# Start-up rework: column matrices built with a TensorE broadcast and a ScalarE base, and first-block row weights shared between GpSimd and VectorE

A Trainium2 kernel in raw Bass, reviewed for correctness before it was run.

## The reference

~~~python
import numpy as np
import jax
import jax.numpy as jnp
def _softmax(x, axis=-1):
    return jax.nn.softmax(x, axis=axis)
def _gelu(x):
    return jax.nn.gelu(x, approximate=True)
def _silu(x):
    return jax.nn.silu(x)
def _sigmoid(x):
    return jax.nn.sigmoid(x)
def _layernorm(x, axis=-1, eps=1e-05):
    m = jnp.mean(x, axis=axis, keepdims=True)
    v = jnp.var(x, axis=axis, keepdims=True)
    return (x - m) / jnp.sqrt(v + eps)
def _scatter_add(tgt, idx, src, axis=0):
    return tgt.at[idx].add(src)
def _segment_sum(src, seg, n):
    return jax.ops.segment_sum(src, seg, n)
kernel_name = 'mk_conv_seq_d2_conv_nchw16_r2_a29974'
def setup_inputs(seed: int=0):
    np.random.seed(seed)
    _w = jnp.asarray
    def _rec_inputs():
        import jax
        import jax.numpy as jnp
        _gk = jax.random.key(seed)
        x = -7.109e-05 + 0.9999 * jax.random.normal(jax.random.fold_in(_gk, 1), (1, 16, 1024, 1024), jnp.float32)
        return x
    x = _rec_inputs()
    def _L0_conv_setup():
        import jax, jax.numpy as jnp
        import numpy as np
        B, H, T, S = (1, 16, 1024, 1024)
        G, I = (1, 2)
        M = H // G
        key = jax.random.key(seed)
        ks = jax.random.split(key, 8)
        scale = 0.02
        return {'inputs': jax.random.normal(ks[0], (B, H, T, S), dtype=jnp.float32), 'w': jax.random.normal(ks[1], (G, M, M), dtype=jnp.float32) * scale, 'qw1': jax.random.normal(ks[2], (B, T, G, I, M), dtype=jnp.float32) * scale, 'qw2': jax.random.normal(ks[3], (B, T, G, I, M), dtype=jnp.float32) * scale, 'kw1': jax.random.normal(ks[4], (B, S, G, I, M), dtype=jnp.float32) * scale, 'kw2': jax.random.normal(ks[5], (B, S, G, I, M), dtype=jnp.float32) * scale, 'qdd': jax.random.normal(ks[6], (B, T, G, M), dtype=jnp.float32) * scale, 'kdd': jax.random.normal(ks[7], (B, S, G, M), dtype=jnp.float32) * scale}
    _L0_conv_all = _L0_conv_setup()
    _L0_conv_in = {k: v for k, v in _L0_conv_all.items() if k in ('w', 'qw1', 'qw2', 'kw1', 'kw2', 'qdd', 'kdd')}
    del _L0_conv_all
    def _L1_conv_setup():
        import jax, jax.numpy as jnp
        import numpy as np
        B, H, T, S = (1, 16, 1024, 1024)
        G, I = (1, 2)
        M = H // G
        key = jax.random.key(seed)
        ks = jax.random.split(key, 8)
        scale = 0.02
        return {'inputs': jax.random.normal(ks[0], (B, H, T, S), dtype=jnp.float32), 'w': jax.random.normal(ks[1], (G, M, M), dtype=jnp.float32) * scale, 'qw1': jax.random.normal(ks[2], (B, T, G, I, M), dtype=jnp.float32) * scale, 'qw2': jax.random.normal(ks[3], (B, T, G, I, M), dtype=jnp.float32) * scale, 'kw1': jax.random.normal(ks[4], (B, S, G, I, M), dtype=jnp.float32) * scale, 'kw2': jax.random.normal(ks[5], (B, S, G, I, M), dtype=jnp.float32) * scale, 'qdd': jax.random.normal(ks[6], (B, T, G, M), dtype=jnp.float32) * scale, 'kdd': jax.random.normal(ks[7], (B, S, G, M), dtype=jnp.float32) * scale}
    _L1_conv_all = _L1_conv_setup()
    _L1_conv_in = {k: v for k, v in _L1_conv_all.items() if k in ('w', 'qw1', 'qw2', 'kw1', 'kw2', 'qdd', 'kdd')}
    del _L1_conv_all
    return {'x': x, 'L0_conv_w': _L0_conv_in['w'], 'L0_conv_qw1': _L0_conv_in['qw1'], 'L0_conv_qw2': _L0_conv_in['qw2'], 'L0_conv_kw1': _L0_conv_in['kw1'], 'L0_conv_kw2': _L0_conv_in['kw2'], 'L0_conv_qdd': _L0_conv_in['qdd'], 'L0_conv_kdd': _L0_conv_in['kdd'], 'L1_conv_w': _L1_conv_in['w'], 'L1_conv_qw1': _L1_conv_in['qw1'], 'L1_conv_qw2': _L1_conv_in['qw2'], 'L1_conv_kw1': _L1_conv_in['kw1'], 'L1_conv_kw2': _L1_conv_in['kw2'], 'L1_conv_qdd': _L1_conv_in['qdd'], 'L1_conv_kdd': _L1_conv_in['kdd']}
def reference(x, L0_conv_w, L0_conv_qw1, L0_conv_qw2, L0_conv_kw1, L0_conv_kw2, L0_conv_qdd, L0_conv_kdd, L1_conv_w, L1_conv_qw1, L1_conv_qw2, L1_conv_kw1, L1_conv_kw2, L1_conv_qdd, L1_conv_kdd):
    import jax
    import jax.numpy as jnp
    def _L0_conv_ref(inputs, w, qw1, qw2, kw1, kw2, qdd, kdd):
        import jax, jax.numpy as jnp
        import numpy as np
        B, H, T, S = (1, 16, 1024, 1024)
        G, I = (1, 2)
        M = H // G
        b, h, t, s = inputs.shape
        x = inputs.reshape(b, G, h // G, t, s)
        wI = w + jnp.eye(w.shape[-1], dtype=w.dtype)
        ret = jnp.einsum('BGMTS,GMN->BGNTS', x, wI)
        hq = jnp.einsum('BGMTS,BTGIM->BGITS', x, qw1)
        ret = ret + jnp.einsum('BGITS,BTGIM->BGMTS', hq, qw2)
        hk = jnp.einsum('BGMTS,BSGIM->BGITS', x, kw1)
        ret = ret + jnp.einsum('BGITS,BSGIM->BGMTS', hk, kw2)
        ret = ret + x * qdd.transpose(0, 2, 3, 1)[:, :, :, :, None]
        ret = ret + x * kdd.transpose(0, 2, 3, 1)[:, :, :, None, :]
        return ret.reshape(b, h, t, s)
    def _L1_conv_ref(inputs, w, qw1, qw2, kw1, kw2, qdd, kdd):
        import jax, jax.numpy as jnp
        import numpy as np
        B, H, T, S = (1, 16, 1024, 1024)
        G, I = (1, 2)
        M = H // G
        b, h, t, s = inputs.shape
        x = inputs.reshape(b, G, h // G, t, s)
        wI = w + jnp.eye(w.shape[-1], dtype=w.dtype)
        ret = jnp.einsum('BGMTS,GMN->BGNTS', x, wI)
        hq = jnp.einsum('BGMTS,BTGIM->BGITS', x, qw1)
        ret = ret + jnp.einsum('BGITS,BTGIM->BGMTS', hq, qw2)
        hk = jnp.einsum('BGMTS,BSGIM->BGITS', x, kw1)
        ret = ret + jnp.einsum('BGITS,BSGIM->BGMTS', hk, kw2)
        ret = ret + x * qdd.transpose(0, 2, 3, 1)[:, :, :, :, None]
        ret = ret + x * kdd.transpose(0, 2, 3, 1)[:, :, :, None, :]
        return ret.reshape(b, h, t, s)
    def _gn(v, G=8, eps=1e-05):
        B_, C_, H_, W_ = v.shape
        g = v.reshape(B_, G, C_ // G, H_, W_)
        m = jnp.mean(g, axis=(2, 3, 4), keepdims=True)
        s = jnp.var(g, axis=(2, 3, 4), keepdims=True)
        return ((g - m) / jnp.sqrt(s + eps)).reshape(v.shape)
    def _ln_c(v, eps=1e-06):
        m = jnp.mean(v, axis=1, keepdims=True)
        s = jnp.var(v, axis=1, keepdims=True)
        return (v - m) / jnp.sqrt(s + eps)
    def _ln_t(v, eps=1e-05):
        m = jnp.mean(v, axis=-1, keepdims=True)
        s = jnp.var(v, axis=-1, keepdims=True)
        return (v - m) / jnp.sqrt(s + eps)
    def _to_tokens(v):
        B_, C_, H_, W_ = v.shape
        return v.reshape(B_, C_, H_ * W_).transpose(0, 2, 1)
    def _from_tokens(t, like):
        B_, C_, H_, W_ = like.shape
        return t.transpose(0, 2, 1).reshape(B_, C_, H_, W_)
    x = _L0_conv_ref(x, L0_conv_w, L0_conv_qw1, L0_conv_qw2, L0_conv_kw1, L0_conv_kw2, L0_conv_qdd, L0_conv_kdd)
    x = _L1_conv_ref(x, L1_conv_w, L1_conv_qw1, L1_conv_qw2, L1_conv_kw1, L1_conv_kw2, L1_conv_qdd, L1_conv_kdd)
    return x
_drawn_inputs = setup_inputs
def setup_inputs(seed=0):
    import zlib
    import numpy as np
    out = dict(_drawn_inputs(seed))
    spreads = {}
    factors = {'L0_conv_qw1': 8.0,
     'L0_conv_qw2': 8.0,
     'L0_conv_kw1': 8.0,
     'L0_conv_kw2': 8.0,
     'L0_conv_qdd': 2.851,
     'L0_conv_kdd': 2.847,
     'L1_conv_qw1': 8.0,
     'L1_conv_qw2': 8.0,
     'L1_conv_kw1': 8.0,
     'L1_conv_kw2': 8.0,
     'L1_conv_qdd': 2.851,
     'L1_conv_kdd': 2.847}
    for name, (base, spread) in spreads.items():
        noise = np.random.default_rng([zlib.crc32(name.encode()), seed]).standard_normal(out[name].shape)
        drawn = base * np.exp(spread * noise) if base else spread * noise
        out[name] = jnp.asarray(drawn.astype(out[name].dtype))
    for name, factor in factors.items():
        out[name] = (out[name] * factor).astype(out[name].dtype)
    return out
~~~

## The kernel before

This version passed the check below.

~~~python
import concourse.bass as bass
from concourse import mybir
from contextlib import ExitStack
P = 128
CH = 16
SPLIT = P // CH
T, S = 1024, 1024
COLS = S // SPLIT
ROWS = 128
BLOCKS = T // ROWS
RANK = 2
LAYERS = 2
PAIR = 2
GRP = 4
GROUPS = ROWS // GRP
RING = 4
LAG = 2
CHUNK = 8
CHUNKS = ROWS // CHUNK
CHUNK2 = CHUNK // PAIR
PER_CHUNK = CHUNK // GRP
SLACK = 3
SLOTS = 4
PARAMS = 2 * RANK * CH + CH
DMA = 16
FLAT = CHUNK * COLS
HALF = COLS // 2
PROD_TURN = 2
DVE_T2 = [g for g in range(GROUPS) if g < RING or g % 4 == 1]
POOL_T2 = [g for g in range(GROUPS) if g not in DVE_T2]
def cross_conv_kernel(nc, x, first_rows, row_params, col_left, col_right, w, products, out):
    f32 = mybir.dt.float32
    ALU = mybir.AluOpType
    ACT = mybir.ActivationFunctionType
    ctx = ExitStack()
    with ctx:
        def sb(name, shape):
            return ctx.enter_context(nc.sbuf_tensor(name, shape, f32))
        def sem(name):
            return ctx.enter_context(nc.semaphore(name))
        PAIRS = (ROWS + SLACK * CHUNK) // PAIR
        X = sb("X", [P, PAIRS, COLS, PAIR])
        Y = sb("Y", [P, PAIRS, COLS, PAIR])
        OUT = sb("OUT", [P, SLOTS, CHUNK2, COLS, PAIR])
        RT = sb("RT", [P, LAYERS, ROWS, CH])
        RS = sb("RS", [P, LAYERS, COLS, CH])
        WA = sb("WA", [P, RING, GRP, CH, SPLIT])
        WB = sb("WB", [P, RING, GRP, CH, SPLIT])
        PROD = sb("PROD", [P, LAYERS, RANK, CH, CH])
        QP = sb("QP", [P, LAYERS, PARAMS])
        ident = sb("ident", [P, P])
        mask = sb("mask", [P, SPLIT])
        delta = sb("delta", [P, CH])
        warm = sb("warm", [P, 1])
        later = RT[:, 1].rearrange("q t n -> q (t n)")
        KL = later[:, 0:LAYERS * (RANK + 1) * COLS].rearrange("q (l i s) -> q l i s", l=LAYERS, i=RANK + 1)
        at = LAYERS * (RANK + 1) * COLS
        WI = later[:, at:at + LAYERS * CH].rearrange("q (l n) -> q l n", l=LAYERS)
        at += LAYERS * CH
        QF = later[:, at:at + PARAMS]
        at += PARAMS
        PF = later[:, at:at + RANK * CH * CH].rearrange("q (i c n) -> q i c n", i=RANK, c=CH)
        KR0 = OUT[:, :, :, :, :].rearrange("q a b c d -> q (a b c d)").rearrange(
            "q (h i s n) -> q h i s n", h=2, i=RANK, s=HALF)
        KR1 = [buf[:, ROWS // PAIR:PAIRS, :, :].rearrange("q a b c -> q (a b c)")[:, 0:RANK * HALF * CH].rearrange(
            "q (i s n) -> q i s n", i=RANK, s=HALF) for buf in (Y, X)]
        PA = [ctx.enter_context(nc.psum_tensor(f"PA{i}", [P, GRP, P], f32)) for i in range(RING)]
        PB = [ctx.enter_context(nc.psum_tensor(f"PB{i}", [P, GRP, P], f32)) for i in range(RING)]
        x_loaded = [sem(f"x_loaded{j}") for j in range(CHUNKS)]
        first_loaded = sem("first_loaded")
        left_loaded = sem("left_loaded")
        right_loaded = [sem(f"right_loaded{h}") for h in range(3)]
        q_loaded = sem("q_loaded")
        ident_step = sem("ident_step")
        ident_ready = sem("ident_ready")
        mask_ready = sem("mask_ready")
        act_step = sem("act_step")
        dve_step = sem("dve_step")
        prod_step = sem("prod_step")
        first_prod = sem("first_prod")
        first_stored = sem("first_stored")
        prod_ready = sem("prod_ready")
        prod_stored = sem("prod_stored")
        rt_loaded = [sem(f"rt_loaded{l}") for l in range(LAYERS)]
        rs_ready = sem("rs_ready")
        wa_ready = sem("wa_ready")
        wb_ready = sem("wb_ready")
        a_full = sem("a_full")
        a_done = sem("a_done")
        b_full = sem("b_full")
        b_done = sem("b_done")
        stored = [sem(f"stored{n}") for n in range(SLOTS)]
        def before_t1(k):
            return 2 * GROUPS * k
        def before_s2(k):
            return 2 * GROUPS * k + GROUPS
        def before_s1(k):
            return 2 * GROUPS * k
        def before_t2(k):
            return 2 * GROUPS * k + GROUPS
        def pair_place(k):
            return SLACK * CHUNK2 * (k % 2)
        def pair_at(k, j):
            if isinstance(j, int) and j >= SLACK:
                return CHUNK2 * j
            return CHUNK2 * j + (ROWS // PAIR) * (k % 2)
        def t2_chunk(o):
            return (o + SLACK) % CHUNKS
        def t2_group(g):
            return PER_CHUNK * t2_chunk(g // PER_CHUNK) + g % PER_CHUNK
        def first(k):
            return isinstance(k, int) and k == 0
        def group_rows(buf, pair):
            return buf[:, bass.ds(pair, GRP // PAIR), :, :].rearrange("q a s c -> q a c s")
        def group_columns(buf, k, s):
            return buf[:, bass.ds(pair_place(k), ROWS // PAIR), bass.ds(s, GRP), :].rearrange("q a s c -> q s a c")
        def by_rows(bank):
            return bank[:, :, :].rearrange("q (a c) s -> q a c s", c=PAIR)
        def by_columns(bank):
            return bank[:, :, :].rearrange("q s (a c) -> q s a c", c=PAIR)
        def spread(engine, dst, compact, at, ready):
            shape = [P, GRP, CH, SPLIT]
            r = compact[:, bass.ds(at, GRP), :].unsqueeze(3).broadcast_to(shape)
            m = mask[:, :].unsqueeze(1).unsqueeze(2).broadcast_to(shape)
            engine.tensor_tensor(dst, r, m, ALU.mult).then_inc(ready, 1)
        block = ctx.enter_context(nc.Block())
        @block.sync
        def _(sp):
            def load_x(k, j):
                sp.dma_start(X[:, bass.ds(pair_at(k, j), CHUNK2), :, :].rearrange("q a s c -> q (a s c)"),
                             x[bass.ds(k * CHUNKS + j, 1)].rearrange("b q v -> (b q) v")).then_inc(x_loaded[j], DMA)
            def store(k, o):
                sp.dma_start(out[bass.ds(k * CHUNKS + t2_chunk(o), 1)].rearrange("b q v -> (b q) v"),
                             OUT[:, o % SLOTS].rearrange("q a s c -> q (a s c)")).then_inc(stored[o % SLOTS], DMA)
            def load_right(dst, l, h, signal):
                sp.dma_start(dst.rearrange("q i s n -> q (i s n)"),
                             col_right[l, h].unsqueeze(0).broadcast_to([CH, SPLIT, RANK * HALF * CH])
                             ).then_inc(signal, DMA)
            def load_q(step):
                sp.dma_start(QP[:, :, :].rearrange("q l v -> q (l v)"),
                             row_params[bass.ds(step, 1)].rearrange("b t v -> (b t) v")).then_inc(q_loaded, DMA)
            def store_products(step, l, src, signal):
                sp.dma_start(products[bass.ds(step * LAYERS + l, 1)].rearrange("b c t n -> (b t) c n"),
                             src).then_inc(signal, DMA)
            def load_rt(step, l):
                sp.dma_start(RT[:, l].rearrange("q t n -> q (t n)"),
                             products[bass.ds(step * LAYERS + l, 1)].rearrange("b c t n -> (b c) (t n)").unsqueeze(1)
                             .broadcast_to([CH, SPLIT, ROWS * CH])).then_inc(rt_loaded[l], DMA)
            def s_phase(k, more):
                if more:
                    if not first(k):
                        sp.wait_ge(b_done, before_s1(k))
                    else:
                        sp.wait_ge(rs_ready, LAYERS)
                    for j in range(SLACK):
                        load_x(k + 1, j)
                sp.wait_ge(prod_stored, DMA * LAYERS * (k + 1))
                if first(k):
                    sp.wait_ge(rs_ready, LAYERS)
                else:
                    sp.wait_ge(wb_ready, before_s1(k))
                load_rt(k, 1)
                if more:
                    sp.wait_ge(wa_ready, before_s2(k))
                    load_rt(k, 0)
                    sp.wait_ge(prod_ready, LAYERS * (k + 2))
                    for l in range(LAYERS):
                        store_products(k + 1, l, PROD[:, l, 0], prod_stored)
            def t_phase(k, more, params):
                if params:
                    load_q(k + 2)
                for o in range(CHUNKS):
                    sp.wait_ge(b_done, before_t2(k) + PER_CHUNK * (o + 1))
                    store(k, o)
                    if more and o + SLACK < CHUNKS:
                        load_x(k + 1, o + SLACK)
            sp.dma_start(QF, first_rows).then_inc(first_loaded, DMA)
            load_x(0, 0)
            load_q(0)
            sp.dma_start(KL.rearrange("q l i s -> q (l i s)"), col_left).then_inc(left_loaded, DMA)
            sp.dma_start(WI.rearrange("q l n -> q (l n)"),
                         w.unsqueeze(1).broadcast_to([CH, SPLIT, LAYERS * CH])).then_inc(left_loaded, DMA)
            load_x(0, 1)
            sp.wait_ge(first_prod, 1)
            store_products(BLOCKS, 0, PF[:, 0], first_stored)
            for h in range(2):
                load_right(KR0[:, h], 0, h, right_loaded[0])
            sp.wait_ge(first_stored, DMA)
            load_rt(BLOCKS, 0)
            load_x(0, 2)
            load_x(0, 3)
            for h in range(2):
                load_right(KR1[h], 1, h, right_loaded[1 + h])
            for j in range(4, CHUNKS):
                load_x(0, j)
            sp.wait_ge(prod_ready, LAYERS)
            for l in range(LAYERS):
                store_products(0, l, PROD[:, l, 0], prod_stored)
            load_q(1)
            s_phase(0, True)
            t_phase(0, True, True)
            with sp.Fori(1, BLOCKS - 2) as k:
                s_phase(k, True)
                t_phase(k, True, True)
            s_phase(BLOCKS - 2, True)
            t_phase(BLOCKS - 2, True, False)
            s_phase(BLOCKS - 1, False)
            t_phase(BLOCKS - 1, False, False)
            for slot in stored:
                sp.wait_ge(slot, DMA * BLOCKS * CHUNKS // SLOTS)
        @block.gpsimd
        def _(pool):
            def row_matrices(l, before):
                shape = [P, CH, CH]
                q1, q2 = ([QP[:, l, (RANK * j + i) * CH:(RANK * j + i + 1) * CH] for i in range(RANK)]
                          for j in range(2))
                prod = PROD[:, l]
                for i in range(RANK):
                    nc.gpsimd.tensor_tensor(prod[:, i], q1[i].unsqueeze(2).broadcast_to(shape),
                                            q2[i].unsqueeze(1).broadcast_to(shape), ALU.mult
                                            ).then_inc(prod_step, 1)
                pool.wait_ge(prod_step, before + RANK)
                nc.gpsimd.tensor_tensor(prod[:, 0], prod[:, 0], prod[:, 1], ALU.add).then_inc(prod_step, 1)
                pool.wait_ge(prod_step, before + RANK + 1)
                diagonal = prod[:, 0].rearrange("t c n -> t (c n)")[:, 0:CH * CH:CH + 1]
                nc.gpsimd.tensor_tensor(diagonal, diagonal, QP[:, l, 2 * RANK * CH:PARAMS], ALU.add
                                        ).then_inc(prod_ready, 1)
            def products_of(step):
                pool.wait_ge(q_loaded, DMA * (step + 1))
                if not first(step):
                    pool.wait_ge(prod_stored, DMA * LAYERS * step)
                for l in range(LAYERS):
                    row_matrices(l, (RANK + 1) * (LAYERS * step + l))
            def phase(compact, before, start, end, there, count):
                with pool.Fori(start, end) as it:
                    pool.wait_ge(there, count)
                    for i in range(RING):
                        pool.wait_ge(a_full, before + RING * it + i - RING + 1)
                        spread(nc.gpsimd, WA[:, i], compact, GRP * (RING * it + i), wa_ready)
            def s2_weights(k, more):
                if more:
                    phase(RS[:, 1], before_s2(k), 0, PROD_TURN, rs_ready, LAYERS)
                    products_of(k + 1)
                    phase(RS[:, 1], before_s2(k), PROD_TURN, GROUPS // RING, rs_ready, LAYERS)
                else:
                    phase(RS[:, 1], before_s2(k), 0, GROUPS // RING, rs_ready, LAYERS)
            def t1_weights(k):
                phase(RT[:, 0], before_t1(k), 0, GROUPS // RING, rt_loaded[0], DMA * (k + 1))
            nc.gpsimd.memset(ident[:, :], 0.0).then_inc(ident_step, 1)
            pool.wait_ge(ident_step, 1)
            nc.gpsimd.affine_select(out=ident[:, :], in_=ident[:, :], compare_op=ALU.not_equal, fill=1.0,
                                    base=0, pattern=[[-1, P]], channel_multiplier=1).then_inc(ident_ready, 1)
            products_of(0)
            pool.wait_ge(mask_ready, 2)
            pool.wait_ge(rt_loaded[0], DMA)
            for i in range(RING):
                spread(nc.gpsimd, WA[:, i], RT[:, 0], GRP * i, wa_ready)
            phase(RT[:, 0], before_t1(0), 1, GROUPS // RING, rt_loaded[0], DMA)
            s2_weights(0, True)
            t1_weights(1)
            with pool.Fori(1, BLOCKS - 1) as k:
                s2_weights(k, True)
                t1_weights(k + 1)
            s2_weights(BLOCKS - 1, False)
            pool.wait_ge(rt_loaded[1], DMA * BLOCKS)
            for n, g in enumerate(POOL_T2):
                if n < RING:
                    pool.wait_ge(a_full, before_t1(BLOCKS) + n - RING + 1)
                else:
                    pool.wait_ge(b_full, before_t2(BLOCKS - 1) + POOL_T2[n - RING] + 1)
                spread(nc.gpsimd, WA[:, n % RING], RT[:, 1], GRP * t2_group(g), wa_ready)
        @block.scalar
        def _(act):
            act.wait_ge(mask_ready, 1)
            nc.scalar.activation(warm[:, :], mask[:, 0:1], ACT.Copy).then_inc(act_step, 1)
            def t1_copies(k):
                for g in range(GROUPS):
                    act.wait_ge(a_full, before_t1(k) + g + 1)
                    pair = pair_at(k, g // PER_CHUNK) + GRP // PAIR * (g % PER_CHUNK)
                    nc.scalar.activation(group_rows(Y, pair), by_rows(PA[g % RING]), ACT.Copy).then_inc(a_done, 1)
            def s2_copies(k):
                with act.Fori(0, GROUPS // RING) as it:
                    for i in range(RING):
                        act.wait_ge(a_full, before_s2(k) + RING * it + i + 1)
                        nc.scalar.activation(group_columns(X, k, GRP * (RING * it + i)), by_columns(PA[i]), ACT.Copy
                                             ).then_inc(a_done, 1)
            t1_copies(0)
            s2_copies(0)
            with act.Fori(1, BLOCKS) as k:
                t1_copies(k)
                s2_copies(k)
        @block.vector
        def _(dve):
            step = [0]
            def chained(instruction):
                step[0] += 1
                instruction.then_inc(dve_step, 1)
                dve.wait_ge(dve_step, step[0])
            def masks():
                dve.wait_ge(ident_ready, 1)
                by = ident[:, :].rearrange("q (c p) -> q c p", p=SPLIT)
                nc.vector.tensor_reduce(mask[:, :], by.rearrange("q c p -> q p c"), mybir.AxisListType.X, ALU.add
                                        ).then_inc(mask_ready, 1)
                nc.vector.tensor_reduce(delta[:, :], by, mybir.AxisListType.X, ALU.add).then_inc(mask_ready, 1)
            def first_matrices():
                dve.wait_ge(first_loaded, DMA)
                shape = [P, CH, CH]
                q1, q2 = ([QF[:, (RANK * j + i) * CH:(RANK * j + i + 1) * CH] for i in range(RANK)]
                          for j in range(2))
                for i in range(RANK):
                    chained(nc.vector.tensor_tensor(PF[:, i], q1[i].unsqueeze(2).broadcast_to(shape),
                                                    q2[i].unsqueeze(1).broadcast_to(shape), ALU.mult))
                chained(nc.vector.tensor_tensor(PF[:, 0], PF[:, 0], PF[:, 1], ALU.add))
                diagonal = PF[:, 0].rearrange("t c n -> t (c n)")[:, 0:CH * CH:CH + 1]
                nc.vector.tensor_tensor(diagonal, diagonal, QF[:, 2 * RANK * CH:PARAMS], ALU.add
                                        ).then_inc(first_prod, 1)
            def column_matrices(l, h, right, last):
                shape = [P, HALF, CH]
                at = RS[:, l, HALF * h:HALF * (h + 1), :]
                left = [KL[:, l, i, HALF * h:HALF * (h + 1)].unsqueeze(2).broadcast_to(shape)
                        for i in range(RANK + 1)]
                chained(nc.vector.tensor_tensor(at, left[0], right[:, 0], ALU.mult))
                chained(nc.vector.tensor_tensor(right[:, 1], left[1], right[:, 1], ALU.mult))
                chained(nc.vector.tensor_tensor(right[:, 0], left[2],
                                                delta[:, :].unsqueeze(1).broadcast_to(shape), ALU.mult))
                chained(nc.vector.tensor_tensor(at, at, right[:, 1], ALU.add))
                chained(nc.vector.tensor_tensor(at, at, right[:, 0], ALU.add))
                final = nc.vector.tensor_tensor(at, at, WI[:, l, :].unsqueeze(1).broadcast_to(shape), ALU.add)
                if last:
                    final.then_inc(rs_ready, 1)
            def add_columns(i, k, g):
                at = group_columns(Y, k, GRP * g)
                nc.vector.tensor_tensor(at, by_columns(PB[i]), at, ALU.add).then_inc(b_done, 1)
            def add_rows(k, g):
                o = g // PER_CHUNK
                inner = GRP // PAIR * (g % PER_CHUNK)
                nc.vector.tensor_tensor(group_rows(OUT[:, o % SLOTS], inner), by_rows(PB[g % RING]),
                                        group_rows(X, pair_at(k, t2_chunk(o)) + inner), ALU.add).then_inc(b_done, 1)
            def s1_weights(i, g):
                spread(nc.vector, WB[:, i], RS[:, 0], GRP * g, wb_ready)
            def t2_weights(slot, g):
                spread(nc.vector, WB[:, slot], RT[:, 1], GRP * t2_group(g), wb_ready)
            def s_phase(k):
                with dve.Fori(0, GROUPS // RING - 1) as it:
                    dve.wait_ge(a_done, before_s2(k))
                    for i in range(RING):
                        dve.wait_ge(b_full, before_s1(k) + RING * it + i + 1)
                        add_columns(i, k, RING * it + i)
                        s1_weights(i, RING * it + i + RING)
                dve.wait_ge(rt_loaded[1], DMA * (k + 1))
                for i in range(RING):
                    g = GROUPS - RING + i
                    dve.wait_ge(b_full, before_s1(k) + g + 1)
                    add_columns(i, k, g)
                    t2_weights(i, i)
            def t_phase(k, last):
                dve.wait_ge(a_done, before_t1(k + 1))
                for g in range(GROUPS):
                    o = g // PER_CHUNK
                    dve.wait_ge(b_full, before_t2(k) + g + 1)
                    if g % PER_CHUNK == 0 and not (first(k) and o < SLOTS):
                        dve.wait_ge(stored[o % SLOTS], DMA * (CHUNKS // SLOTS * k + o // SLOTS))
                    add_rows(k, g)
                    if last:
                        n = DVE_T2.index(g) + RING if g in DVE_T2 else len(DVE_T2)
                        if n < len(DVE_T2):
                            t2_weights(n % RING, DVE_T2[n])
                    elif g + RING < GROUPS:
                        t2_weights(g % RING, g + RING)
                    else:
                        s1_weights(g % RING, g + RING - GROUPS)
            masks()
            first_matrices()
            dve.wait_ge(left_loaded, 2 * DMA)
            for l in range(LAYERS):
                chained(nc.vector.tensor_tensor(WI[:, l, :], WI[:, l, :], delta[:, :], ALU.add))
            dve.wait_ge(right_loaded[0], 2 * DMA)
            for h in range(2):
                column_matrices(0, h, KR0[:, h], h == 1)
            for h in range(2):
                dve.wait_ge(right_loaded[1 + h], DMA)
                column_matrices(1, h, KR1[h], h == 1)
            dve.wait_ge(rs_ready, 1)
            for i in range(RING):
                s1_weights(i, i)
            s_phase(0)
            t_phase(0, False)
            with dve.Fori(1, BLOCKS - 1) as k:
                s_phase(k)
                t_phase(k, False)
            s_phase(BLOCKS - 1)
            t_phase(BLOCKS - 1, True)
        @block.tensor
        def _(pe):
            def row(buf, pair, r):
                return buf[:, bass.ds(pair + r // PAIR, 1), :, r % PAIR:r % PAIR + 1].rearrange("q a s c -> q (a s c)")
            def column(buf, k, s):
                return buf[:, bass.ds(pair_place(k), ROWS // PAIR), bass.ds(s, 1), :].rearrange("q a s c -> q (a s) c")
            def multiply_rows(bank, weights, buf, pair, full):
                for r in range(GRP):
                    last = nc.tensor.matmul(bank[:, r, :], weights[:, r].rearrange("q n p -> q (n p)"),
                                            row(buf, pair, r), start=True, stop=True)
                last.then_inc(full, 1)
            def multiply_columns(bank, weights, buf, k, g, full):
                for r in range(GRP):
                    last = nc.tensor.matmul(bank[:, r, :].rearrange("q (a c) -> q a c", c=PAIR),
                                            weights[:, r].rearrange("q n p -> q (n p)"),
                                            column(buf, k, GRP * g + r), start=True, stop=True)
                last.then_inc(full, 1)
            def t1(k, g):
                j = g // PER_CHUNK
                if g % PER_CHUNK == 0:
                    pe.wait_ge(x_loaded[j], DMA * (k + 1))
                pe.wait_ge(wa_ready, before_t1(k) + g + 1)
                if not (first(k) and g < RING):
                    pe.wait_ge(a_done, before_t1(k) + g - RING + 1)
                multiply_rows(PA[g % RING], WA[:, g % RING], X,
                              pair_at(k, j) + GRP // PAIR * (g % PER_CHUNK), a_full)
            def s2(i, k, g):
                pe.wait_ge(wa_ready, before_s2(k) + g + 1)
                pe.wait_ge(a_done, before_s2(k) + g - RING + 1)
                pe.wait_ge(b_done, before_s1(k) + g + 1)
                multiply_columns(PA[i], WA[:, i], Y, k, g, a_full)
            def s1(i, k, g):
                pe.wait_ge(wb_ready, before_s1(k) + g + 1)
                if not (first(k) and isinstance(g, int) and g < RING):
                    pe.wait_ge(b_done, before_s1(k) + g - RING + 1)
                multiply_columns(PB[i], WB[:, i], X, k, g, b_full)
            def t2(k, g, last):
                o = g // PER_CHUNK
                if not last:
                    pe.wait_ge(wb_ready, before_t2(k) + g + 1)
                    weights = WB[:, g % RING]
                elif g in DVE_T2:
                    n = DVE_T2.index(g)
                    pe.wait_ge(wb_ready, before_t2(k) + n + 1)
                    weights = WB[:, n % RING]
                else:
                    n = POOL_T2.index(g)
                    pe.wait_ge(wa_ready, before_t1(k + 1) + n + 1)
                    weights = WA[:, n % RING]
                pe.wait_ge(b_done, before_t2(k) + max(0, g - RING + 1))
                multiply_rows(PB[g % RING], weights, Y,
                              pair_at(k, t2_chunk(o)) + GRP // PAIR * (g % PER_CHUNK), b_full)
            def s_phase(k):
                for g in range(RING):
                    s1(g, k, g)
                    if g >= LAG:
                        s2(g - LAG, k, g - LAG)
                with pe.Fori(1, GROUPS // RING) as it:
                    for i in range(RING):
                        s1(i, k, RING * it + i)
                        s2((i - LAG) % RING, k, RING * it + i - LAG)
                for g in range(GROUPS - LAG, GROUPS):
                    s2(g % RING, k, g)
            def block_steps(k):
                s_phase(k)
                for g in range(GROUPS):
                    t2(k, g, False)
                    t1(k + 1, g)
            for g in range(GROUPS):
                t1(0, g)
            block_steps(0)
            with pe.Fori(1, BLOCKS - 1) as k:
                block_steps(k)
            s_phase(BLOCKS - 1)
            for g in range(GROUPS):
                t2(BLOCKS - 1, g, True)
def kernel(**inputs):
    import numpy as _np
    import concourse.bacc as _bacc
    from concourse import mybir as _mybir
    from concourse.bass_utils import run_bass_kernel_spmd as _run
    nc = _bacc.Bacc("TRN2", target_bir_lowering=False, num_devices=1, dynamic_dma_scratch_size=1024)
    par = {n: [_np.asarray(inputs[f"L{l}_conv_{n}"]) for l in range(LAYERS)]
           for n in ('w', 'qw1', 'qw2', 'qdd', 'kw1', 'kw2', 'kdd')}
    xs = _np.asarray(inputs['x']).reshape(CH, BLOCKS, CHUNKS, CHUNK2, PAIR, SPLIT, COLS).transpose(1, 2, 0, 5, 3, 6, 4)
    rows = [_np.concatenate([par['qw1'][l].reshape(T, RANK * CH), par['qw2'][l].reshape(T, RANK * CH),
                             par['qdd'][l].reshape(T, CH)], axis=1).reshape(BLOCKS, ROWS, PARAMS)
            for l in range(LAYERS)]
    following = _np.concatenate([rows[0][1:], _np.zeros_like(rows[0][:1])], axis=0)
    steps = _np.stack([following, rows[1]], axis=2)
    left = _np.stack([_np.concatenate([par['kw1'][l].reshape(SPLIT, COLS, RANK, CH),
                                       par['kdd'][l].reshape(SPLIT, COLS, 1, CH)], axis=2)
                      for l in range(LAYERS)]).transpose(4, 1, 0, 3, 2)
    right = _np.stack([par['kw2'][l].reshape(SPLIT, 2, HALF, RANK, CH) for l in range(LAYERS)]
                      ).transpose(0, 2, 1, 4, 3, 5)
    weights = _np.stack([par['w'][l].reshape(CH, CH) for l in range(LAYERS)], axis=1)
    arrays = {"in_x_dram": xs.reshape(BLOCKS * CHUNKS, P, FLAT),
              "in_first_dram": rows[0][0],
              "in_rows_dram": steps.reshape(BLOCKS, ROWS, LAYERS * PARAMS),
              "in_left_dram": left.reshape(P, LAYERS * (RANK + 1) * COLS),
              "in_right_dram": right.reshape(LAYERS, 2, SPLIT, RANK * HALF * CH),
              "in_w_dram": weights.reshape(CH, LAYERS * CH)}
    arrays = {name: _np.ascontiguousarray(a) for name, a in arrays.items()}
    aps = {name: nc.dram_tensor(name, a.shape, _mybir.dt.from_np(a.dtype), kind="ExternalInput").ap()
           for name, a in arrays.items()}
    products = nc.dram_tensor("products", (BLOCKS * LAYERS + 1, CH, ROWS, CH), _mybir.dt.float32).ap()
    out = nc.dram_tensor("out_0_dram", (BLOCKS * CHUNKS, P, FLAT), _mybir.dt.float32, kind="ExternalOutput").ap()
    cross_conv_kernel(nc, aps["in_x_dram"], aps["in_first_dram"], aps["in_rows_dram"], aps["in_left_dram"],
                      aps["in_right_dram"], aps["in_w_dram"], products, out)
    r = _run(nc, [arrays], core_ids=[0])
    got = _np.asarray(r.results[0]["out_0_dram"]).reshape(BLOCKS, CHUNKS, CH, SPLIT, CHUNK2, COLS, PAIR)
    return _np.ascontiguousarray(got.transpose(2, 0, 1, 4, 6, 3, 5)).reshape(1, CH, T, S)
~~~

## The change

The change shortens the prologue before the first block. `kw2` is loaded once on eight partitions, and a selector matmul into the `PB` banks broadcasts it to all 128. VectorE multiplies each bank by the left factors and adds it onto a base that ScalarE writes into `RS`. The first block's T1 weights are split, with VectorE making every fourth group, and the first row matrices arrive in two DMAs so that TensorE can start early.

~~~diff
--- before.py
+++ after.py
@@ -23,10 +23,16 @@
 SLOTS = 4
 PARAMS = 2 * RANK * CH + CH
 DMA = 16
 FLAT = CHUNK * COLS
-HALF = COLS // 2
 PROD_TURN = 2
+PARTS = 4
+PART = COLS // PARTS
+UNITS = LAYERS * PARTS * RANK
+AHEAD = 6
+SHARE = 4
+SHARED = GROUPS // SHARE
+FIRST_ROWS = 32
 DVE_T2 = [g for g in range(GROUPS) if g < RING or g % 4 == 1]
 POOL_T2 = [g for g in range(GROUPS) if g not in DVE_T2]
 def cross_conv_kernel(nc, x, first_rows, row_params, col_left, col_right, w, products, out):
     f32 = mybir.dt.float32
@@ -59,18 +65,27 @@
         at += LAYERS * CH
         QF = later[:, at:at + PARAMS]
         at += PARAMS
         PF = later[:, at:at + RANK * CH * CH].rearrange("q (i c n) -> q i c n", i=RANK, c=CH)
-        KR0 = OUT[:, :, :, :, :].rearrange("q a b c d -> q (a b c d)").rearrange(
-            "q (h i s n) -> q h i s n", h=2, i=RANK, s=HALF)
-        KR1 = [buf[:, ROWS // PAIR:PAIRS, :, :].rearrange("q a b c -> q (a b c)")[:, 0:RANK * HALF * CH].rearrange(
-            "q (i s n) -> q i s n", i=RANK, s=HALF) for buf in (Y, X)]
+        at += RANK * CH * CH
+        sel = later[:, at:at + P]
+        VALUES = RANK * COLS * CH
+        KR = [[OUT[0:SPLIT, :, :, :, :].rearrange("q a b c d -> q (a b c d)")[:, 0:VALUES]],
+              [buf[0:SPLIT, ROWS // PAIR:PAIRS, :, :].rearrange("q a b c -> q (a b c)")[:, 0:VALUES // 2]
+               for buf in (Y, X)]]
         PA = [ctx.enter_context(nc.psum_tensor(f"PA{i}", [P, GRP, P], f32)) for i in range(RING)]
         PB = [ctx.enter_context(nc.psum_tensor(f"PB{i}", [P, GRP, P], f32)) for i in range(RING)]
         x_loaded = [sem(f"x_loaded{j}") for j in range(CHUNKS)]
         first_loaded = sem("first_loaded")
         left_loaded = sem("left_loaded")
         right_loaded = [sem(f"right_loaded{h}") for h in range(3)]
+        sel_ready = sem("sel_ready")
+        wi_ready = sem("wi_ready")
+        base_ready = sem("base_ready")
+        right_full = sem("right_full")
+        right_done = sem("right_done")
+        rt_first = sem("rt_first")
+        wa_shared = sem("wa_shared")
         q_loaded = sem("q_loaded")
         ident_step = sem("ident_step")
         ident_ready = sem("ident_ready")
         mask_ready = sem("mask_ready")
@@ -81,9 +96,8 @@
         first_stored = sem("first_stored")
         prod_ready = sem("prod_ready")
         prod_stored = sem("prod_stored")
         rt_loaded = [sem(f"rt_loaded{l}") for l in range(LAYERS)]
-        rs_ready = sem("rs_ready")
         wa_ready = sem("wa_ready")
         wb_ready = sem("wb_ready")
         a_full = sem("a_full")
         a_done = sem("a_done")
@@ -97,8 +111,15 @@
         def before_s1(k):
             return 2 * GROUPS * k
         def before_t2(k):
             return 2 * GROUPS * k + GROUPS
+        def wa_made(groups):
+            return groups - SHARED
+        def shared(g):
+            return g % SHARE == SHARE - 1
+        def units_after(m):
+            left = UNITS - AHEAD
+            return range(AHEAD + left * m // SHARED, AHEAD + left * (m + 1) // SHARED)
         def pair_place(k):
             return SLACK * CHUNK2 * (k % 2)
         def pair_at(k, j):
             if isinstance(j, int) and j >= SLACK:
@@ -131,12 +152,11 @@
                              x[bass.ds(k * CHUNKS + j, 1)].rearrange("b q v -> (b q) v")).then_inc(x_loaded[j], DMA)
             def store(k, o):
                 sp.dma_start(out[bass.ds(k * CHUNKS + t2_chunk(o), 1)].rearrange("b q v -> (b q) v"),
                              OUT[:, o % SLOTS].rearrange("q a s c -> q (a s c)")).then_inc(stored[o % SLOTS], DMA)
-            def load_right(dst, l, h, signal):
-                sp.dma_start(dst.rearrange("q i s n -> q (i s n)"),
-                             col_right[l, h].unsqueeze(0).broadcast_to([CH, SPLIT, RANK * HALF * CH])
-                             ).then_inc(signal, DMA)
+            def load_right(l, h, signal):
+                n = VALUES // len(KR[l])
+                sp.dma_start(KR[l][h], col_right[l, :, n * h:n * (h + 1)]).then_inc(signal, DMA)
             def load_q(step):
                 sp.dma_start(QP[:, :, :].rearrange("q l v -> q (l v)"),
                              row_params[bass.ds(step, 1)].rearrange("b t v -> (b t) v")).then_inc(q_loaded, DMA)
             def store_products(step, l, src, signal):
@@ -145,24 +165,31 @@
             def load_rt(step, l):
                 sp.dma_start(RT[:, l].rearrange("q t n -> q (t n)"),
                              products[bass.ds(step * LAYERS + l, 1)].rearrange("b c t n -> (b c) (t n)").unsqueeze(1)
                              .broadcast_to([CH, SPLIT, ROWS * CH])).then_inc(rt_loaded[l], DMA)
+            def load_rows(first_row, rows, signal):
+                sp.dma_start(RT[:, 0, first_row:first_row + rows].rearrange("q t n -> q (t n)"),
+                             products[BLOCKS * LAYERS:BLOCKS * LAYERS + 1, :, first_row:first_row + rows]
+                             .rearrange("b c t n -> (b c) (t n)").unsqueeze(1)
+                             .broadcast_to([CH, SPLIT, rows * CH])).then_inc(signal, DMA)
             def s_phase(k, more):
                 if more:
                     if not first(k):
                         sp.wait_ge(b_done, before_s1(k))
                     else:
-                        sp.wait_ge(rs_ready, LAYERS)
+                        sp.wait_ge(right_done, UNITS)
                     for j in range(SLACK):
                         load_x(k + 1, j)
                 sp.wait_ge(prod_stored, DMA * LAYERS * (k + 1))
                 if first(k):
-                    sp.wait_ge(rs_ready, LAYERS)
+                    sp.wait_ge(right_done, UNITS)
                 else:
                     sp.wait_ge(wb_ready, before_s1(k))
                 load_rt(k, 1)
                 if more:
-                    sp.wait_ge(wa_ready, before_s2(k))
+                    sp.wait_ge(wa_ready, wa_made(before_s2(k)))
+                    if first(k):
+                        sp.wait_ge(wa_shared, SHARED)
                     load_rt(k, 0)
                     sp.wait_ge(prod_ready, LAYERS * (k + 2))
                     for l in range(LAYERS):
                         store_products(k + 1, l, PROD[:, l, 0], prod_stored)
@@ -174,25 +201,24 @@
                     store(k, o)
                     if more and o + SLACK < CHUNKS:
                         load_x(k + 1, o + SLACK)
             sp.dma_start(QF, first_rows).then_inc(first_loaded, DMA)
-            load_x(0, 0)
-            load_q(0)
+            load_right(0, 0, right_loaded[0])
             sp.dma_start(KL.rearrange("q l i s -> q (l i s)"), col_left).then_inc(left_loaded, DMA)
             sp.dma_start(WI.rearrange("q l n -> q (l n)"),
                          w.unsqueeze(1).broadcast_to([CH, SPLIT, LAYERS * CH])).then_inc(left_loaded, DMA)
-            load_x(0, 1)
+            load_q(0)
+            load_x(0, 0)
             sp.wait_ge(first_prod, 1)
             store_products(BLOCKS, 0, PF[:, 0], first_stored)
             for h in range(2):
-                load_right(KR0[:, h], 0, h, right_loaded[0])
+                load_right(1, h, right_loaded[1 + h])
+            load_x(0, 1)
             sp.wait_ge(first_stored, DMA)
-            load_rt(BLOCKS, 0)
+            load_rows(0, FIRST_ROWS, rt_first)
             load_x(0, 2)
-            load_x(0, 3)
-            for h in range(2):
-                load_right(KR1[h], 1, h, right_loaded[1 + h])
-            for j in range(4, CHUNKS):
+            load_rows(FIRST_ROWS, ROWS - FIRST_ROWS, rt_loaded[0])
+            for j in range(3, CHUNKS):
                 load_x(0, j)
             sp.wait_ge(prod_ready, LAYERS)
             for l in range(LAYERS):
                 store_products(0, l, PROD[:, l, 0], prod_stored)
@@ -238,25 +264,29 @@
                         pool.wait_ge(a_full, before + RING * it + i - RING + 1)
                         spread(nc.gpsimd, WA[:, i], compact, GRP * (RING * it + i), wa_ready)
             def s2_weights(k, more):
                 if more:
-                    phase(RS[:, 1], before_s2(k), 0, PROD_TURN, rs_ready, LAYERS)
+                    phase(RS[:, 1], before_s2(k), 0, PROD_TURN, right_done, UNITS)
                     products_of(k + 1)
-                    phase(RS[:, 1], before_s2(k), PROD_TURN, GROUPS // RING, rs_ready, LAYERS)
+                    phase(RS[:, 1], before_s2(k), PROD_TURN, GROUPS // RING, right_done, UNITS)
                 else:
-                    phase(RS[:, 1], before_s2(k), 0, GROUPS // RING, rs_ready, LAYERS)
+                    phase(RS[:, 1], before_s2(k), 0, GROUPS // RING, right_done, UNITS)
             def t1_weights(k):
                 phase(RT[:, 0], before_t1(k), 0, GROUPS // RING, rt_loaded[0], DMA * (k + 1))
             nc.gpsimd.memset(ident[:, :], 0.0).then_inc(ident_step, 1)
             pool.wait_ge(ident_step, 1)
             nc.gpsimd.affine_select(out=ident[:, :], in_=ident[:, :], compare_op=ALU.not_equal, fill=1.0,
                                     base=0, pattern=[[-1, P]], channel_multiplier=1).then_inc(ident_ready, 1)
             products_of(0)
             pool.wait_ge(mask_ready, 2)
-            pool.wait_ge(rt_loaded[0], DMA)
-            for i in range(RING):
-                spread(nc.gpsimd, WA[:, i], RT[:, 0], GRP * i, wa_ready)
-            phase(RT[:, 0], before_t1(0), 1, GROUPS // RING, rt_loaded[0], DMA)
+            pool.wait_ge(rt_first, DMA)
+            for g in range(GROUPS):
+                if not shared(g):
+                    if GRP * g >= FIRST_ROWS:
+                        pool.wait_ge(rt_loaded[0], DMA)
+                    if g >= RING:
+                        pool.wait_ge(a_full, before_t1(0) + g - RING + 1)
+                    spread(nc.gpsimd, WA[:, g % RING], RT[:, 0], GRP * g, wa_ready)
             s2_weights(0, True)
             t1_weights(1)
             with pool.Fori(1, BLOCKS - 1) as k:
                 s2_weights(k, True)
@@ -283,8 +313,15 @@
                     for i in range(RING):
                         act.wait_ge(a_full, before_s2(k) + RING * it + i + 1)
                         nc.scalar.activation(group_columns(X, k, GRP * (RING * it + i)), by_columns(PA[i]), ACT.Copy
                                              ).then_inc(a_done, 1)
+            def base(l):
+                for n in range(CH):
+                    nc.scalar.activation(RS[:, l, :, n:n + 1].rearrange("q s n -> q (s n)"), KL[:, l, RANK], ACT.Identity,
+                                         bias=WI[:, l, n:n + 1], scale=delta[:, n:n + 1]).then_inc(base_ready, 1)
+            act.wait_ge(wi_ready, LAYERS)
+            for l in range(LAYERS):
+                base(l)
             t1_copies(0)
             s2_copies(0)
             with act.Fori(1, BLOCKS) as k:
                 t1_copies(k)
@@ -301,8 +338,9 @@
                 by = ident[:, :].rearrange("q (c p) -> q c p", p=SPLIT)
                 nc.vector.tensor_reduce(mask[:, :], by.rearrange("q c p -> q p c"), mybir.AxisListType.X, ALU.add
                                         ).then_inc(mask_ready, 1)
                 nc.vector.tensor_reduce(delta[:, :], by, mybir.AxisListType.X, ALU.add).then_inc(mask_ready, 1)
+                dve.wait_ge(mask_ready, 2)
             def first_matrices():
                 dve.wait_ge(first_loaded, DMA)
                 shape = [P, CH, CH]
                 q1, q2 = ([QF[:, (RANK * j + i) * CH:(RANK * j + i + 1) * CH] for i in range(RANK)]
@@ -313,22 +351,18 @@
                 chained(nc.vector.tensor_tensor(PF[:, 0], PF[:, 0], PF[:, 1], ALU.add))
                 diagonal = PF[:, 0].rearrange("t c n -> t (c n)")[:, 0:CH * CH:CH + 1]
                 nc.vector.tensor_tensor(diagonal, diagonal, QF[:, 2 * RANK * CH:PARAMS], ALU.add
                                         ).then_inc(first_prod, 1)
-            def column_matrices(l, h, right, last):
-                shape = [P, HALF, CH]
-                at = RS[:, l, HALF * h:HALF * (h + 1), :]
-                left = [KL[:, l, i, HALF * h:HALF * (h + 1)].unsqueeze(2).broadcast_to(shape)
-                        for i in range(RANK + 1)]
-                chained(nc.vector.tensor_tensor(at, left[0], right[:, 0], ALU.mult))
-                chained(nc.vector.tensor_tensor(right[:, 1], left[1], right[:, 1], ALU.mult))
-                chained(nc.vector.tensor_tensor(right[:, 0], left[2],
-                                                delta[:, :].unsqueeze(1).broadcast_to(shape), ALU.mult))
-                chained(nc.vector.tensor_tensor(at, at, right[:, 1], ALU.add))
-                chained(nc.vector.tensor_tensor(at, at, right[:, 0], ALU.add))
-                final = nc.vector.tensor_tensor(at, at, WI[:, l, :].unsqueeze(1).broadcast_to(shape), ALU.add)
-                if last:
-                    final.then_inc(rs_ready, 1)
+            def column_unit(u):
+                l, part, i = u // (PARTS * RANK), u // RANK % PARTS, u % RANK
+                bank = PB[u % RING][:, :, :].rearrange("q a s -> q (a s)").rearrange("q (s n) -> q s n", n=CH)
+                at = RS[:, l, PART * part:PART * (part + 1), :]
+                left = KL[:, l, i, PART * part:PART * (part + 1)].unsqueeze(2).broadcast_to([P, PART, CH])
+                dve.wait_ge(right_full, u + 1)
+                chained(nc.vector.tensor_tensor(bank, bank, left, ALU.mult))
+                dve.wait_ge(base_ready, CH * (l + 1))
+                nc.vector.tensor_tensor(at, bank, at, ALU.add).then_inc(right_done, 1)
+                dve.wait_ge(right_done, u + 1)
             def add_columns(i, k, g):
                 at = group_columns(Y, k, GRP * g)
                 nc.vector.tensor_tensor(at, by_columns(PB[i]), at, ALU.add).then_inc(b_done, 1)
             def add_rows(k, g):
@@ -369,19 +403,27 @@
                         t2_weights(g % RING, g + RING)
                     else:
                         s1_weights(g % RING, g + RING - GROUPS)
             masks()
+            nc.vector.tensor_copy(sel.rearrange("q (c p) -> q c p", p=SPLIT),
+                                  mask[:, :].unsqueeze(1).broadcast_to([P, CH, SPLIT])).then_inc(sel_ready, 1)
             first_matrices()
             dve.wait_ge(left_loaded, 2 * DMA)
             for l in range(LAYERS):
-                chained(nc.vector.tensor_tensor(WI[:, l, :], WI[:, l, :], delta[:, :], ALU.add))
-            dve.wait_ge(right_loaded[0], 2 * DMA)
-            for h in range(2):
-                column_matrices(0, h, KR0[:, h], h == 1)
-            for h in range(2):
-                dve.wait_ge(right_loaded[1 + h], DMA)
-                column_matrices(1, h, KR1[h], h == 1)
-            dve.wait_ge(rs_ready, 1)
+                nc.vector.tensor_tensor(WI[:, l, :], WI[:, l, :], delta[:, :], ALU.add).then_inc(wi_ready, 1)
+            for u in range(AHEAD):
+                column_unit(u)
+            for m in range(SHARED):
+                g = SHARE * m + SHARE - 1
+                dve.wait_ge(rt_first, DMA)
+                if GRP * g >= FIRST_ROWS:
+                    dve.wait_ge(rt_loaded[0], DMA)
+                if g >= RING:
+                    dve.wait_ge(a_full, before_t1(0) + g - RING + 1)
+                spread(nc.vector, WA[:, g % RING], RT[:, 0], GRP * g, wa_shared)
+                for u in units_after(m):
+                    column_unit(u)
+            dve.wait_ge(right_done, UNITS // LAYERS)
             for i in range(RING):
                 s1_weights(i, i)
             s_phase(0)
             t_phase(0, False)
@@ -410,15 +452,20 @@
             def t1(k, g):
                 j = g // PER_CHUNK
                 if g % PER_CHUNK == 0:
                     pe.wait_ge(x_loaded[j], DMA * (k + 1))
-                pe.wait_ge(wa_ready, before_t1(k) + g + 1)
+                if first(k) and shared(g):
+                    pe.wait_ge(wa_shared, g // SHARE + 1)
+                elif first(k):
+                    pe.wait_ge(wa_ready, g + 1 - g // SHARE)
+                else:
+                    pe.wait_ge(wa_ready, wa_made(before_t1(k) + g + 1))
                 if not (first(k) and g < RING):
                     pe.wait_ge(a_done, before_t1(k) + g - RING + 1)
                 multiply_rows(PA[g % RING], WA[:, g % RING], X,
                               pair_at(k, j) + GRP // PAIR * (g % PER_CHUNK), a_full)
             def s2(i, k, g):
-                pe.wait_ge(wa_ready, before_s2(k) + g + 1)
+                pe.wait_ge(wa_ready, wa_made(before_s2(k) + g + 1))
                 pe.wait_ge(a_done, before_s2(k) + g - RING + 1)
                 pe.wait_ge(b_done, before_s1(k) + g + 1)
                 multiply_columns(PA[i], WA[:, i], Y, k, g, a_full)
             def s1(i, k, g):
@@ -436,9 +483,9 @@
                     pe.wait_ge(wb_ready, before_t2(k) + n + 1)
                     weights = WB[:, n % RING]
                 else:
                     n = POOL_T2.index(g)
-                    pe.wait_ge(wa_ready, before_t1(k + 1) + n + 1)
+                    pe.wait_ge(wa_ready, wa_made(before_t1(k + 1) + n + 1))
                     weights = WA[:, n % RING]
                 pe.wait_ge(b_done, before_t2(k) + max(0, g - RING + 1))
                 multiply_rows(PB[g % RING], weights, Y,
                               pair_at(k, t2_chunk(o)) + GRP // PAIR * (g % PER_CHUNK), b_full)
@@ -457,9 +504,25 @@
                 s_phase(k)
                 for g in range(GROUPS):
                     t2(k, g, False)
                     t1(k + 1, g)
+            def fill(u):
+                l, place = u // (PARTS * RANK), u % (PARTS * RANK)
+                per = PARTS * RANK // len(KR[l])
+                pe.wait_ge(right_loaded[l + place // per], DMA)
+                if u >= RING:
+                    pe.wait_ge(right_done, u - RING + 1)
+                at = place % per * PART * CH
+                nc.tensor.matmul(PB[u % RING][:, :, :].rearrange("q a s -> q (a s)"), sel[0:SPLIT],
+                                 KR[l][place // per][:, at:at + PART * CH], start=True, stop=True
+                                 ).then_inc(right_full, 1)
+            pe.wait_ge(sel_ready, 1)
+            for u in range(AHEAD):
+                fill(u)
             for g in range(GROUPS):
+                if g % SHARE == 1:
+                    for u in units_after(g // SHARE):
+                        fill(u)
                 t1(0, g)
             block_steps(0)
             with pe.Fori(1, BLOCKS - 1) as k:
                 block_steps(k)
@@ -482,16 +545,16 @@
     steps = _np.stack([following, rows[1]], axis=2)
     left = _np.stack([_np.concatenate([par['kw1'][l].reshape(SPLIT, COLS, RANK, CH),
                                        par['kdd'][l].reshape(SPLIT, COLS, 1, CH)], axis=2)
                       for l in range(LAYERS)]).transpose(4, 1, 0, 3, 2)
-    right = _np.stack([par['kw2'][l].reshape(SPLIT, 2, HALF, RANK, CH) for l in range(LAYERS)]
-                      ).transpose(0, 2, 1, 4, 3, 5)
+    right = _np.stack([par['kw2'][l].reshape(SPLIT, PARTS, PART, RANK, CH) for l in range(LAYERS)]
+                      ).transpose(0, 1, 2, 4, 3, 5)
     weights = _np.stack([par['w'][l].reshape(CH, CH) for l in range(LAYERS)], axis=1)
     arrays = {"in_x_dram": xs.reshape(BLOCKS * CHUNKS, P, FLAT),
               "in_first_dram": rows[0][0],
               "in_rows_dram": steps.reshape(BLOCKS, ROWS, LAYERS * PARAMS),
               "in_left_dram": left.reshape(P, LAYERS * (RANK + 1) * COLS),
-              "in_right_dram": right.reshape(LAYERS, 2, SPLIT, RANK * HALF * CH),
+              "in_right_dram": right.reshape(LAYERS, SPLIT, RANK * COLS * CH),
               "in_w_dram": weights.reshape(CH, LAYERS * CH)}
     arrays = {name: _np.ascontiguousarray(a) for name, a in arrays.items()}
     aps = {name: nc.dram_tensor(name, a.shape, _mybir.dt.from_np(a.dtype), kind="ExternalInput").ap()
            for name, a in arrays.items()}
~~~

## The check

The check is the build for the chip, then a run in the instruction-level simulator with its race detector on. The run must end, and the outputs must be finite and agree with the reference within bounds. The ways it can end:

A. it passes
B. a data race: two accesses to the same memory (SBUF, PSUM or DRAM) that nothing orders, a PSUM bank conflict among them
C. a semaphore race: a wait that different increments can meet, or an increment or clear that is not ordered with a wait and can change what the wait sees
D. deadlock or hang: instructions wait on each other for ever, whether the build finds the cycle, the simulator stops, or the run times out
E. NaN or inf turns up in an output or on the way
F. wrong values: finite, but they differ from the reference by more than the check allows
G. a read of memory that was never written or still holds another tile's data, or an access out of bounds
H. the build refuses the kernel: no space, an operand or instruction that the hardware rules do not allow, or a check of the builder such as low-precision accumulation
I. the chip stops the program with an error

## The review, before the run

**PB banks during start-up (riskiest).** `fill(u)` writes `PB[u % RING]`, and `column_unit(u)` reads and rewrites it.
- RAW: `dve.wait_ge(right_full, u + 1)`.
- Reuse: `pe.wait_ge(right_done, u - RING + 1)` means unit u-4 has finished.
- Hand-over: the first four `s1` calls skip `b_done`. They do wait for `wb_ready`, which VectorE raises only after `dve.wait_ge(right_done, u + 1)` for u=15. No bank is shared at that point.

**Deadlock.** `units_after(m)` gives [6],[7],[8],[9,10],[11],[12],[13],[14,15], which is ten units after the six ahead. TensorE fills them before t1 groups 1,5,…,29, and VectorE consumes them after its spread of group 4m+3.
- One case is `fill(10)` at g=13. It needs `right_done` 7, so unit 6, which VectorE does at m=0.
- `fill(15)` at g=29 needs 12, so unit 11, done at m=4.
- VectorE at m needs `a_full` 4m, so t1 of group 4m-1, whose weights it made at m-1.
- Units 0–5 need `base_ready` 16. ScalarE needs only `wi_ready` 2, raised before any unit. No cycle.

**WA ring.** Shared groups satisfy g%4==3, so VectorE owns slot 3 and GpSimd slots 0–2 during t1(0).
- TensorE waits `g + 1 - g // SHARE`. At g=4 this is 4, matching groups 0,1,2,4.
- GpSimd makes 24 in the first block, so `wa_made` subtracting 8 is right in every later t1, s2 and final t2.
- GpSimd first rewrites slot 3 in S2 after `a_full` 32, past TensorE's last read of VectorE's weights.

**RT[:, 0].** Rows 0–31 signal `rt_first` and rows 32–127 signal `rt_loaded[0]`. Both engines add the second wait when `GRP * g >= FIRST_ROWS`; group 7 ends at row 31. The overwrite `load_rt(0, 0)` waits for `wa_ready` 24 and `wa_shared` 8. `rt_loaded[0]` still gains 16 per step.

**Scratch in RT[:, 1].** KL 768, WI 32, QF 80, PF 512 and sel 128 end at 1520 of 2048. `load_rt(0, 1)` waits for `right_done` 16. That covers TensorE's reads of sel (through `right_full`), ScalarE's reads of KL and WI (through `base_ready` 32) and VectorE's. PF's store was closed by `first_stored`.

**KR aliases.**
- Layer 0 fills `OUT[0:8]` exactly (4096 values). VectorE next writes OUT after all units.
- Layer 1 uses pairs 64–71 of Y and X. Block 0 uses pairs 0–63 only.
- `load_x(1, j<3)` waits for `right_done` 16. ScalarE reaches Y's tail only in t1_copies(1), long after the last fill.

**RS.** ScalarE writes the base, and VectorE waits `CH * (l + 1)` before adding. The second rank's add follows `right_done` on the same slice. GpSimd reads layer 1 after 16 units.

**Same-engine hazards.** `dve.wait_ge(mask_ready, 2)` now precedes sel and the WI adds. The PSUM multiply is `chained` before the add.

**Layout and maths.** `sel[k, c*8+p]` is 1 where p==k, so the matmul copies split p to every channel. The host order (layer, split, part, rank, column, n) matches `place = part*RANK + i` and 512-value steps. The base is kdd·delta + w + delta, as before.

**Hardware rules.** Output is 512 fp32, one full bank. Both matmul operands start at partition 0 with K=8. Each VectorE op has one PSUM input and fp32 output. The Trainium skill's ScalarE page ("Activation LUTs") allows scale and bias as `[128,1]` operands. The one-column `rearrange` has the same form as `row()`. No SBUF tensor was added.

**Uninitialised reads and names.** Parts × ranks cover all 128 columns, and each `KR` load is complete before the fills that read it. No use of `rs_ready` or `HALF` remains.

The least trusted place is the interleaving of `units_after` on TensorE and VectorE together with the PB hand-over. The numbers above close it.

A 88%, B 3%, C 1%, D 2%, E 1%, F 2%, G 1%, H 2%, I 0%.

Forecast: A.

## The result

The version passed the check. It also gave the right result on a Trainium2 chip.

## Why

The run ended with right values and the race detector stayed silent, both in the simulator check; the chip also gave the right result. The reasons below come from the code. The slips named are not run.

**The borrowed PB banks.** Start-up runs 16 units through four banks.
- `pe.wait_ge(right_done, u - RING + 1)` lets `fill(u)` write a bank only after unit u-4 has been read out.
- `dve.wait_ge(right_full, u + 1)` orders the other direction.
- `s1` for groups 0 to 3 of block 0 skips `b_done`, but it waits for `wb_ready`. VectorE raises that only after its wait for `right_done` 16.
- With `u - RING` in place of `u - RING + 1`, `fill(4)` would wait for 0 and could overwrite bank 0 while unit 0 reads it.

**Progress.** On TensorE, `fill(10)` stands before `t1(0, 13)` and needs `right_done` 7. Unit 6 supplies the seventh increment, and VectorE runs it at m=0, right after the group 3 spread. `fill(15)`, before group 29, needs 12; unit 11 at m=4 supplies that. VectorE at m waits for `a_full` 4m, so it needs group 4m-1, whose weights it made one turn earlier. Each of these waits points back to work that does not depend on it.

**The changed weight count.** GpSimd now makes 24 of the first 32 groups, and VectorE counts its eight on `wa_shared`. `wa_made` takes 8 off every later wait on `wa_ready`.
- Suppose `s2` had kept the old count. In block 0, TensorE's first `s2` would wait for `wa_ready` 33.
- GpSimd could reach only 28, which is 24 plus S2 groups 0 to 3. Before its spread for group 4 it waits for `a_full` 33, which that same first `s2` raises. Neither would move.

**The split load of RT[:, 0].** Rows 0–31 signal `rt_first` and the rest signal `rt_loaded[0]`. `if GRP * g >= FIRST_ROWS` tests only a group's first row. That is enough because 32 is a multiple of 4. With `FIRST_ROWS = 30`, group 7 would read rows 30 and 31 with nothing ordering them after their load.

**Reuse of RT[:, 0].** The next load also waits at `sp.wait_ge(wa_shared, SHARED)`. `wa_ready` 24 alone does not itself count VectorE's reads.

**Borrowed SBUF.** KL, WI, QF, PF and `sel` end at column 1520 of 2048 in RT[:, 1]. Layer 0 of `KR` fills 4096 values per partition of OUT, exactly its size. Layer 1 uses pairs 64–71 of Y and X, and block 0 touches only pairs 0–63. The loads that overwrite X's tail and RT[:, 1] wait for `right_done` 16. The last unit needs the last fill and all 32 base activations, so that one count covers TensorE, ScalarE and VectorE.

**Read-after-write on VectorE.** The new `dve.wait_ge(mask_ready, 2)` stands between the reductions and the copy into `sel`. Each bank multiply is `chained` before the add that reads it. The second rank's add reads `RS` after `dve.wait_ge(right_done, u + 1)`.

**Values.** The host order layer, split, part, rank, column, n puts unit `place` at offset `place * 512`, which `fill` and `column_unit` decode alike. The base, kdd·delta plus WI, appears once; each rank adds one product.

The evidence does not show whether start-up became shorter: no timing is shown. It also does not show which waits are redundant, since no run leaves one out.

## On a chip

A simulator pass alone does not show how the engines' real timing treats a same-engine read-after-write; the Trainium skill's VectorE page ("VectorE: DVE Perf Modes") reports stale reads on trn2 where no semaphore stands between two such operations. Here the code puts waits at those places, and the reported chip run gave the right result. Speed on the chip is not shown.

## The review in hindsight

The forecast was A and the version passed. The deciding step was working the interleaving out with numbers: "It needs `right_done` 7, so unit 6, which VectorE does at m=0", together with the hand-over argument that `wb_ready` follows `right_done` 16. The count of 24 GpSimd groups against `wa_made` closed the second large risk, and the check that group 7 ends at row 31 closed the split load.

One step was argued loosely. For Y's tail the review says ScalarE arrives there "long after the last fill". Elapsed time orders nothing. The real order is in the code: `act.wait_ge(a_full, before_t1(k) + g + 1)` in `t1_copies` waits for a block 1 matmul that TensorE issues after all 16 fills, and by then `right_done` has reached 16 through the `wb_ready` chain. The conclusion was right, but that line should have been quoted.

## What to carry to other kernels

When part of a counted stream moves to another engine, recompute every later wait on the old semaphore with real numbers, and give the moved part its own count in the wait that guards the buffer's reuse. When start-up work borrows banks or buffers of the main loop, find the first loop access that skips its usual wait and name the semaphore that takes its place. When a load is split in two, check that no consumer's group straddles the split. Order reuse by a chain of waits, never by how late something seems to happen.
